# A change to a kernel

A Trainium2 kernel in raw Bass. Each change is traced through the code before it is run; then its result is given, and at the end why.

## The inputs

From the reference program:

~~~python
kernel_name = 'mk_gnn_resnorm_d2_gnn_r8_8b49ae'
~~~

The reference program's inputs, by name, type and shape:

~~~text
x: float32 [12500, 64]
src: int32 [400000]
dst: int32 [400000]
edge_attr_32: float32 [400000, 32]
L0_gnn_W1n: float32 [64, 128]
L0_gnn_b1n: float32 [128]
L0_gnn_W2n: float32 [128, 64]
L0_gnn_b2n: float32 [64]
L0_gnn_W1e: float32 [32, 64]
L0_gnn_b1e: float32 [64]
L0_gnn_W2e: float32 [64, 64]
L0_gnn_b2e: float32 [64]
L0_gnn_res_w: float32 [1]
L0_gnn_dp_scale: float32 [1]
L0_gnn_gamma: float32 [64]
L0_gnn_beta: float32 [64]
L1_gnn_W: float32 [64, 64]
L1_gnn_b: float32 [64]
~~~

## The kernel

This version passes the check below. Parts that the changes do not touch are left out, as marked.

~~~python
import concourse.bass as bass
from concourse import mybir
from contextlib import ExitStack
def gnn_two_layers(nc, x, src, dst, edge_attr, W1n, b1n, W2n, b2n, W1e, b1e, W2e, b2e,
                   res_w, dp_scale, gamma, beta, W, b, out):
    f32, i32, bf16 = mybir.dt.float32, mybir.dt.int32, mybir.dt.bfloat16
    ALU, ACT, AX = mybir.AluOpType, mybir.ActivationFunctionType, mybir.AxisListType
    P = 128
    N, D = x.shape
    E, DE = edge_attr.shape
    HN = W1n.shape[1]
    EPS = 1e-5
    SLOPE = 0.1
    K = 25
    GE = K * P
    G = E // GE
    assert G * GE == E and HN == P and D == 64 and DE == 32
    B = -(-N // P)
    NL = N - (B - 1) * P
    R = D + 2
    Q = 4
    S = -(-K // Q)
    W_OF = [min(Q, K - Q * s) for s in range(S)]
    BIAS = 2 * S
# ... lines 25 to 31 stand in the diff
            return ctx.enter_context(nc.sbuf_tensor(name, shape, dt))
        def sem(name):
            return ctx.enter_context(nc.semaphore(name))
# ... lines 35 to 65 stand in the diff
        upper_f = sb("upper_f", [P, P])
        counts_T = sb("counts_T", [P, P])
        ones_b = sb("ones_b", [P, P], bf16)
        zeros_b = sb("zeros_b", [1, 512], bf16)
        assert (Q + 1) * B <= 512
        ones_f = sb("ones_f", [1, P])
        w1n = sb("w1n", [P, 2, P])
        w2n = sb("w2n", [P, D])
        b1n_c = sb("b1n_c", [P, 1])
        b2n_r = sb("b2n_r", [1, D])
# ... lines 76 to 82 stand in the diff
        gam = sb("gam", [P, D])
        bet = sb("bet", [P, D])
        scl = sb("scl", [P, 2])
        scale = sb("scale", [P, 1])
        mean = sb("mean", [P, BP])
# ... lines 88 to 102 stand in the diff
        s_wzero = sem("weight_tiles_zeroed")
        s_load = sem("weights_loaded")
# ... lines 105 to 108 left out
        s_rngd = sem("ranges_made")
        s_rngst = sem("ranges_stored")
        s_rngld = [sem("dst_ranges_loaded"), sem("src_ranges_loaded")]
# ... lines 112 to 120 left out
        s_ea = [sem(f"edge_features_in{q}") for q in range(2)]
        s_idx = [sem(f"src_indices_in{q}") for q in range(2)]
        s_ix6 = sem("dst_indices_copied")
        s_tp = sem("edge_transposed")
        s_tc = sem("edge_transpose_copied")
        s_l1 = sem("edge_layer1_done")
# ... lines 127 to 132 stand in the diff
        s_hist = sem("buckets_counted")
        s_total = sem("bucket_totals_ready")
# ... lines 135 to 142 stand in the diff
        s_m4 = [sem(f"node_marks{i}") for i in range(S)]
        s_u4 = [sem(f"node_marks_used{i}") for i in range(S)]
# ... lines 145 to 147 left out
        s_ob4 = sem("buckets_marked_again")
        s_pa = sem("ranks_ready")
        s_pl = sem("places_of_blocks_added")
        s_run = sem("next_places_advanced")
        s_pm = sem("ranks_picked")
        s_pr = sem("positions_summed")
        s_pi = sem("positions_rounded")
# ... lines 155 to 157 left out
        s_free5 = sem("stage5_group_summed")
        s_g2 = sem("hop_rows_made")
        s_g2st = sem("hop_rows_stored")
        s_rows6 = [sem(f"hop_rows_gathered{q}") for q in range(2)]
        s_free6 = sem("stage6_group_summed")
# ... lines 163 to 166 left out
        s_hT = sem("h2_transposed")
        s_hTs = sem("h2_transpose_copied")
        s_lin = sem("last_product_done")
        s_res = sem("residual_added")
        s_fin = sem("output_made")
        s_out = sem("output_stored")
# ... lines 173 to 179 stand in the diff
        def step(g, s):
            return g * S + s
        def through(n):
# ... lines 183 to 188 stand in the diff
            for i in range(apart):
                body(i, 2 * i, 0)
# ... lines 191 to 196 left out
        def over_groups(e, body, apart=0):
            over(e, G, body, apart)
# ... lines 199 to 246 stand in the diff
        @block.sync
        def _(e):
            e.dma_start(dst_g[0:G, :], dst.rearrange("(g e) -> g e", e=GE)).then_inc(s_dg, 16)
# ... lines 250 to 252 left out
            e.dma_start(X[0:NL, B - 1, :], x[(B - 1) * P:N, :]).then_inc(s_xld, 16)
            for i_sb, i_dr in ((src_i, src), (dst_i, dst)):
# ... lines 255 to 265 stand in the diff
                slot = ea[:, q, 0:4, :].rearrange("p k f -> p (k f)").rearrange("p (b f) -> p b f", b=2)
                if isinstance(j, int) and j == NP - 1:
# ... lines 268 to 311 left out
        def _(e):
            e.memset(ident[:, :], 0.0).then_inc(s_fill, 1)
            e.memset(upper_f[:, :], 1.0).then_inc(s_fill, 1)
            e.memset(ones_b[:, :], 1.0).then_inc(s_fill, 1)
            e.memset(zeros_b[:, :], 0.0)
            e.memset(ones_f[:, :], 1.0)
            for q in range(2):
# ... lines 319 to 325 stand in the diff
            e.iota(thr[:, 1:2], [[0, 1]], base=GE - 1, channel_multiplier=GE, **lanes)
            e.wait_ge(s_fill, 3)
            e.affine_select(out=ident[:, :], in_=ident[:, :], compare_op=ALU.not_equal, fill=1.0,
                            base=0, pattern=[[-1, P]], channel_multiplier=1)
            e.affine_select(out=upper[:, :], in_=ones_b[:, :], compare_op=ALU.is_gt, fill=0.0,
                            base=0, pattern=[[1, P]], channel_multiplier=-1)
# ... lines 332 to 366 left out
        @block.scalar
        def _(e):
# ... lines 369 to 375 stand in the diff
                     (gam[:, :], row_of(gamma, P)), (bet[:, :], row_of(beta, P)),
                     (scl[:, 0:1], row_of(dp_scale, P)), (scl[:, 1:2], row_of(res_w, P))]
# ... lines 378 to 380 left out
            for to, of in loads:
                e.dma_start(to, of).then_inc(s_load, 16)
# ... lines 383 to 385 left out
            def node_copies(i, j, q):
                e.wait_ge(s_xT, pair_through(j))
                e.wait_ge(s_n1, pair_through(j - 2))
                nc.scalar.activation(eaT[:, q, :], bank[0][:, q * P:(q + 1) * P],
                                     ACT.Copy).then_inc(s_xTs, 1)
                e.wait_ge(s_n1, pair_through(j))
                e.wait_ge(s_nl, pair_through(j - 2))
                nc.scalar.activation(hb[:, q, :], bank[1 + q][:, 0:2 * P], ACT.Identity,
                                     bias=b1n_c[:, :]).then_inc(s_nb, 1)
# ... lines 395 to 416 stand in the diff
                nc.scalar.activation(std[:, :], var[:, :], ACT.Sqrt).then_inc(s_dev, 1)
            for n in range(3):
                deviation(n)
            e.sem_inc(s_rec, 1)
            def rows_out(i, g, q):
                if not isinstance(i, int) or i > 0:
                    e.wait_ge(s_sc[q], i * (16 * K))
# ... lines 424 to 444 left out
            def h2_copies(i, j, q):
                e.wait_ge(s_hT, pair_through(j))
                e.wait_ge(s_lin, pair_through(j - 2))
                nc.scalar.activation(eaT[:, q, :], bank[0][:, q * P:(q + 1) * P],
                                     ACT.Copy).then_inc(s_hTs, 1)
            over(e, NP, h2_copies)
# ... lines 451 to 465 stand in the diff
            e.wait_ge(s_load, 16 * N_LOADS)
            def node_network(i, j, q):
                e.wait_ge(s_xr[q], (i + 1) * 16 if not (isinstance(j, int) and j == NP - 1) else (i + 2) * 16)
# ... lines 469 to 480 left out
                for h in range(2):
                    o = bank[3 + q][:, h * D:(h + 1) * D]
                    nc.tensor.matmul(o, ones_f[:, :], b2n_r[:, :], start=True, stop=False)
                    mm = nc.tensor.matmul(o, hl[:, q, h * P:(h + 1) * P], w2n[:, :], start=False, stop=True)
# ... lines 485 to 549 stand in the diff
                e.wait_ge(s_rec, g + 1)
                for c in range(4):
                    nc.tensor.matmul(bank[c][:, :], ones_b[0:1, :], zeros_b[:, :], start=True, stop=False)
# ... lines 553 to 558 stand in the diff
                            mm = nc.tensor.matmul(bank[k // 8][:, (k % 8) * D:(k % 8 + 1) * D], OH[:, k, :],
                                                  U[:, bass.ds(blk, 1), :].rearrange("p a f -> p (a f)"),
                                                  start=False, stop=False)
                        mm.then_inc(s_u4[s], 1)
                    e.reg_add(seen4, seen4, 1)
                for c in range(4):
                    mm = nc.tensor.matmul(bank[c][:, :], ones_b[0:1, :], zeros_b[:, :], start=False, stop=True)
                mm.then_inc(s_sel, 1)
                for s in range(S):
# ... lines 568 to 592 stand in the diff
            e.wait_ge(s_wTs, 1)
            def last_product(i, j, q):
                e.wait_ge(s_h2, pair_through(j))
                e.wait_ge(s_hTs, pair_through(j - 2))
                nc.tensor.transpose(bank[0][:, q * P:(q + 1) * P],
                                    hb[:, q, 0:P], ident[:, :]).then_inc(s_hT, 1)
# ... lines 599 to 605 left out
                mm.then_inc(s_lin, 1)
            over(e, NP, last_product)
        @block.vector
        def _(e):
            done = [0]
            def link(ins):
# ... lines 612 to 620 stand in the diff
                e.sem_inc(s_of, n)
            for v in (v2, v5, v6):
                e.sem_inc(v.added, 1)
# ... lines 624 to 628 left out
            nc.vector.memset(ea[:, :, :, :], 0.0).then_inc(s_wzero, 1)
            e.wait_ge(s_dg, 16)
# ... lines 631 to 638 stand in the diff
                e.wait_ge(s_n2, pair_through(j - 2))
                nc.vector.scalar_tensor_tensor(out=hl[:, q, :], in0=hb[:, q, :], scalar=SLOPE,
                                               in1=hb[:, q, :], op0=ALU.mult, op1=ALU.max).then_inc(s_nl, 1)
                e.wait_ge(s_n2, pair_through(j))
                nc.vector.tensor_copy(U[:, bass.ds(j * 2, 2), :],
# ... lines 644 to 684 stand in the diff
            def norm(t, to, squares, n):
# ... lines 686 to 706 left out
            link(nc.vector.tensor_tensor(U[:, :, :], U[:, :, :], bet[:, :].unsqueeze(1).to_broadcast(wide), ALU.add))
# ... lines 708 to 725 stand in the diff
                by_tile = dst_row[:, q, :].rearrange("p (e k) -> p k e", k=K)
# ... lines 727 to 732 stand in the diff
                                                node_id[:, bass.ds(blk, 1)], None,
                                                ALU.is_equal).then_inc(s_m4[s], 1)
                    e.reg_add(seen4, seen4, 1)
# ... lines 736 to 763 stand in the diff
            over_groups(e, marks_and_places)
            e.wait_ge(s_rngld[1], 16)
            def keep_and_mark(i, g, q):
                e.wait_ge(s_m[q], (i + 1) * 16)
                nc.vector.tensor_copy(src_cols(g).unsqueeze(2), msg[:, q, :, D:D + 1].bitcast(i32))
# ... lines 769 to 787 stand in the diff
                h2 = hb[:, q, 0:P].rearrange("p (b f) -> p b f", f=D)
                e.wait_ge(s_hT, pair_through(j - 2))
                nc.vector.tensor_tensor(h2, H[:, pair, :], U[:, pair, :], ALU.add).then_inc(s_ha, 1)
                e.wait_ge(s_ha, j + 1)
                nc.vector.tensor_tensor(h2, h2, dinv[:, pair].unsqueeze(2).to_broadcast([P, 2, D]),
                                        ALU.mult).then_inc(s_h2, 1)
# ... lines 794 to 818 left out
~~~

## The check

Each version is built for the chip and then run in the instruction-level simulator with its race detector on. The run must end, and the outputs must be finite and agree with the reference within bounds. A version can fail by a data race, a semaphore race, a deadlock, NaN or inf, wrong values, a read of memory that it has not written, or a refusal by the build. The simulator fills memory that was never written with NaN and refuses most reads of bytes that still belong to an earlier tile. The race detector takes semaphore waits and drains, with what follows from them, as order. Queue order serves between TensorE's matmuls and transposes, except in the row-tile case below; on another engine it does not order a compute instruction's write after an earlier compute instruction's read, whatever the distance. It also counts as data races, when nothing orders them, two engines on one PSUM bank and 32-partition quadrant, reads included; two matmuls from different row tiles of one tiling mode into one bank and quadrant; and two Pool instructions in which different Q7 cores both read or both write the same 16 partitions, the cores being counted from each operand's start partition. A wait on an engine's compute instruction covers its earlier compute instructions. Most reads of SBUF or PSUM bytes last written under another tensor's name are refused, padding included.

## Change 1, to the kernel above

~~~diff
--- before.py
+++ after.py
@@ -25,7 +25,7 @@
     BP = B
     NP = B // 2
     assert B % 2 == 0 and NP % 2 == 1
-    assert B * Q <= 512
+    assert B * Q <= 512 and S == 7 and G % 2 == 1 and B < 128
     ctx = ExitStack()
     with ctx:
         def sb(name, shape, dt=f32):
@@ -35,31 +35,32 @@
         node_rows = nc.dram_tensor("node_rows", [BP * P, D], f32).ap()
         hop_rows = nc.dram_tensor("hop_rows", [BP * P, D], f32).ap()
         sorted_rows = nc.dram_tensor("sorted_rows", [E, R], f32).ap()
-        range_dram = nc.dram_tensor("range_dram", [4, P], i32).ap()
+        range_dram = nc.dram_tensor("range_dram", [2, P], i32).ap()
         X = sb("X", [P, BP, D])
-        TAB_W = max(B * (D + 1), 2 * GE)
+        TAB_W = max((B + 1) * (D + 1), 2 * GE)
         tab = sb("tab", [P, TAB_W])
         agg0 = tab[:, 0:B * (D + 1)].rearrange("p (b f) -> p b f", f=D + 1)
         dst_row = tab[:, 0:2 * GE].bitcast(i32).rearrange("p (q e) -> p q e", q=2)
         U = sb("U", [P, BP, D])
-        H = sb("H", [P, BP, D])
+        H_all = sb("H", [P, B + 1, D])
+        H = H_all[:, 0:B, :]
         src_i = sb("src_i", [P, G, K], i32)
         dst_i = sb("dst_i", [P, G, K], i32)
         ea = sb("ea", [P, 2, K, DE])
-        eaT = sb("eaT", [P, 2, P])
-        hb = sb("hb", [P, 2, 2 * P])
-        hl = sb("hl", [P, 2, 2 * P])
+        eaT = sb("eaT", [P, 4, P])
+        hb = sb("hb", [P, 4, 2 * P])
+        hl = sb("hl", [P, 4, 2 * P])
         rows = sb("rows", [P, 2, K, D])
         msg = sb("msg", [P, 2, K, R])
         OH = sb("OH", [P, K, P])
-        ob = sb("ob", [P, 2, Q, B], bf16)
-        rank_w = sb("rank_w", [P, Q, B])
+        ob = sb("ob", [P, 3, Q, B], bf16)
+        rank_w = sb("rank_w", [P, 3, Q, B])
         idx = sb("idx", [P, 2, K], i32)
         bucket = sb("bucket", [P, 2, K], i32)
         pos_f = sb("pos_f", [P, 2, K])
         pos_i = sb("pos_i", [P, 2, K], i32)
         iota_n = sb("iota_n", [P, P])
-        block0 = sb("block0", [P, BP])
+        block0 = sb("block0", [P, B + 1])
         node_id = sb("node_id", [P, BP])
         ident = sb("ident", [P, P])
         upper = sb("upper", [P, P], bf16)
@@ -76,7 +77,9 @@
         w1e = sb("w1e", [P, 2, P])
         w2e = sb("w2e", [P, 2, D])
         b1e_c = sb("b1e_c", [P, 1])
-        b2e_r = sb("b2e_r", [1, D])
+        b2e_f = sb("b2e_f", [3, D])
+        b2e_p = sb("b2e_p", [3, 3, D], bf16)
+        b2e_3 = sb("b2e_3", [3, D], bf16)
         w_sb = sb("w_sb", [D, 2, D])
         wT = sb("wT", [P, 2, D])
         b_r = sb("b_r", [1, D])
@@ -88,15 +91,15 @@
         var = sb("var", [P, BP])
         std = sb("std", [P, BP])
         dinv = sb("dinv", [P, BP])
-        count_b = sb("count_b", [P, B])
-        base_b = sb("base_b", [P, B])
+        place = sb("place", [P, 2, B])
         thr = sb("thr", [P, 2])
         cmp_w = sb("cmp_w", [P, 2, B])
         rng_f = sb("rng_f", [P, 2])
         rng_i = sb("rng_i", [P, 2], i32)
         dst_g = OH[:, :, :].rearrange("p k e -> p (k e)").bitcast(i32)
-        rng_d = sb("rng_d", [1, 4, P], i32)
-        bank = [ctx.enter_context(nc.psum_tensor(f"bank{i}", [P, 512], f32)) for i in range(8)]
+        rng_d = sb("rng_d", [1, 2, P], i32)
+        bank = [ctx.enter_context(nc.psum_tensor(f"bank{i}", [P, 512], f32)) for i in range(6)]
+        sums = ctx.enter_context(nc.psum_tensor("sums", [P, 2, 512], f32))
         s_turn = {k: sem(f"{k}_turns") for k in ("sync", "gpsimd", "vector")}
         s_fill = sem("fills_landed")
         s_const = sem("constants_made")
@@ -127,6 +130,7 @@
         s_eb = sem("edge_bias_done")
         s_lk = sem("edge_leaky_done")
         s_l2 = sem("edge_layer2_done")
+        s_b3 = sem("edge_bias_parts_made")
         s_msg = sem("messages_made")
         s_bk = sem("bucket_ids_made")
         s_ob = sem("buckets_marked")
@@ -135,8 +139,7 @@
         s_rows = [[sem(f"rows_gathered{q}_{s}") for s in range(S)] for q in range(2)]
         s_var = sem("variance_made")
         s_dev = sem("deviation_made")
-        s_cT = sem("counts_transposed")
-        s_cTs = sem("counts_transpose_copied")
+        s_cT = sem("counts_spread")
         s_bases = sem("bases_summed")
         s_g1 = sem("stage3_done")
         s_row = [sem(f"dst_row_in{q}") for q in range(2)]
@@ -173,7 +176,7 @@
         class Visits:
             def __init__(self, tag):
                 self.marks = [sem(f"{tag}_marks{s}") for s in range(S)]
-                self.summed = [sem(f"{tag}_summed{s}") for s in range(S)]
+                self.used = [sem(f"{tag}_used{s}") for s in range(S)]
                 self.added = sem(f"{tag}_added")
         v2, v5, v6 = Visits("dst"), Visits("src1"), Visits("src2")
         block = ctx.enter_context(nc.Block())
@@ -183,6 +186,16 @@
             return n + (1 + BIAS)
         def before(g, s):
             return step(g, s) - (1 if s == 0 else 2)
+        def before4(g, s):
+            return step(g, s) - (4 if s >= 4 else 7 if s == 3 else 3)
+        def hidden(s):
+            return bank[1 + s % 2]
+        def edge_out(s):
+            return bank[3 + s % 2]
+        def ahead(g, q, s):
+            if s < S:
+                return g, q, s
+            return None if isinstance(g, int) and g == G - 1 else (g + 1, 1 - q, s - S)
         def tiles(s):
             return slice(Q * s, Q * s + W_OF[s])
         def over(e, count, body, apart=0):
@@ -199,48 +212,72 @@
         def pair_through(j):
             return j + 3
         def block_range(e, g, which):
-            lo = e.value_load(rng_d[0:1, which, bass.ds(g, 1)], min_val=0, max_val=B - 1)
-            hi = e.value_load(rng_d[0:1, which + 1, bass.ds(g, 1)], min_val=0, max_val=B - 1)
-            return lo, hi
+            both = e.value_load(rng_d[0:1, which, bass.ds(g, 1)], min_val=0, max_val=257 * (B - 1))
+            return (e.snap(both & 255, min_val=0, max_val=B - 1),
+                    e.snap(both >> 8, min_val=0, max_val=B - 1))
         N_LOADS = 21
         src_flat = src_i[:, :, :].rearrange("p g k -> p (g k)")
         dst_flat = dst_i[:, :, :].rearrange("p g k -> p (g k)")
-        H_flat = H[:, :, :].rearrange("p b f -> p (b f)")
+        H_flat = H_all[:, :, :].rearrange("p b f -> p (b f)")
         def src_cols(g):
             return src_flat[:, bass.ds(g * K, K)]
         def dst_cols(g):
             return dst_flat[:, bass.ds(g * K, K)]
-        def mark_and_add(e, v, seen, g, which, ids, table, width):
+        def a_block(value):
+            return nc.s_assert_within(value, 0, B - 1, skip_runtime_bounds_check_because=
+                                      "the ranges hold block numbers of the nodes of edges")
+        def mark_and_add(e, v, regs, g, q, which, ids, table, width):
+            seen, last_blk, last_row = regs
             lo, hi = block_range(e, g, which)
-            with e.Fori(lo, hi + 1) as blk:
+            with e.Fori(lo, hi + 1, 2) as blk:
                 n = e.snap(seen)
-                for s in range(S):
-                    w = W_OF[s]
-                    e.wait_ge(v.summed[s], n + 1)
-                    nc.vector.scalar_tensor_tensor(
-                        out=OH[:, tiles(s), :],
-                        in0=ids[:, bass.ds(g * K + Q * s, w)].unsqueeze(2).to_broadcast([P, w, P]),
-                        scalar=block0[:, bass.ds(blk, 1)],
-                        in1=iota_n[:, :].unsqueeze(1).to_broadcast([P, w, P]),
-                        op0=ALU.subtract, op1=ALU.is_equal).then_inc(v.marks[s], 1)
-                e.wait_ge(v.summed[S - 1], n + 2)
-                e.wait_ge(v.added, n + 1)
-                part = table[:, bass.ds(blk * width, width)]
-                nc.vector.tensor_tensor(part, part, bank[5][:, 0:width], ALU.add).then_inc(v.added, 1)
+                blk = a_block(blk)
+                for half in range(2):
+                    for s in range(S):
+                        w = W_OF[s]
+                        e.wait_ge(v.used[s], n * 2 + (half + 1))
+                        nc.vector.scalar_tensor_tensor(
+                            out=OH[:, tiles(s), :],
+                            in0=ids[:, bass.ds(g * K + Q * s, w)].unsqueeze(2).to_broadcast([P, w, P]),
+                            scalar=block0[:, bass.ds(blk + half, 1)],
+                            in1=iota_n[:, :].unsqueeze(1).to_broadcast([P, w, P]),
+                            op0=ALU.subtract, op1=ALU.is_equal).then_inc(v.marks[s], 1)
+                    if half == 0:
+                        add_last(e, v, n, last_blk, last_row, table, width)
+                e.reg_mov(last_row, q)
+                e.reg_mov(last_blk, blk)
                 e.reg_add(seen, seen, 1)
-        def sum_by_node(e, v, seen, g, which, data):
+        def add_last(e, v, n, last_blk, last_row, table, width):
+            first = e.snap(last_blk, min_val=0, max_val=B - 1) * width
+            row = sums[:, bass.ds(e.snap(last_row, min_val=0, max_val=1), 1), 0:2 * width]
+            e.wait_ge(v.used[S - 1], n * 2 + 1)
+            e.wait_ge(v.added, n + 1)
+            part = table[:, bass.ds(first, 2 * width)]
+            nc.vector.tensor_tensor(part, part, row.rearrange("p a f -> p (a f)"), ALU.add)\
+                .then_inc(v.added, 1)
+        def sum_by_node(e, v, regs, g, q, which, data):
+            seen, free = regs
             lo, hi = block_range(e, g, which)
             width = data.shape[2]
-            with e.Fori(lo, hi + 1) as blk:
+            e.reg_add(free, seen, 1)
+            with e.Fori(lo, hi + 1, 2):
                 n = e.snap(seen)
-                e.wait_ge(v.added, n + 1)
-                for s in range(S):
-                    e.wait_ge(v.marks[s], n + 1)
-                    for k in range(Q * s, Q * s + W_OF[s]):
-                        mm = nc.tensor.matmul(bank[5][:, 0:width], OH[:, k, :], data[:, k, :],
-                                              start=(k == 0), stop=(k == K - 1))
-                    mm.then_inc(v.summed[s], 1)
+                e.wait_ge(v.added, e.snap(free))
+                for half in range(2):
+                    for s in range(S):
+                        e.wait_ge(v.marks[s], n * 2 + (half + 1))
+                        for k in range(Q * s, Q * s + W_OF[s]):
+                            mm = nc.tensor.matmul(sums[:, q, half * width:(half + 1) * width],
+                                                  OH[:, k, :], data[:, k, :],
+                                                  start=(k == 0), stop=(k == K - 1))
+                        mm.then_inc(v.used[s], 1)
                 e.reg_add(seen, seen, 1)
+                e.reg_add(free, seen, 2)
+        def open_sums(e, v, width):
+            for s in range(S - 1):
+                e.sem_inc(v.used[s], 1)
+            nc.tensor.matmul(sums[:, 1, 0:2 * width], ones_b[0:1, :], zeros_b[:, 0:2 * width],
+                             start=True, stop=True).then_inc(v.used[S - 1], 1)
         def row_of(v, n):
             return v.rearrange("(a n) -> a n", a=1) if n is None else \
                 v.rearrange("(a n) -> a n", a=1).to_broadcast([n, v.shape[0]])
@@ -255,11 +292,10 @@
                 e.dma_start(i_sb[:, :, :], i_dr.rearrange("(g p k) -> p g k", p=P, k=K)).then_inc(s_ids, 16)
             def spread_ranges(n):
                 e.wait_ge(s_rngd, n + 1)
-                e.dma_start(range_dram[2 * n:2 * n + 2, 0:G].rearrange("a g -> g a"), rng_i[0:G, :],
-                            allow_slow_non_contiguous=True).then_inc(s_rngst, 16)
+                e.dma_start(range_dram[n:n + 1, 0:G].rearrange("a g -> g a"), rng_i[0:G, 0:1])\
+                    .then_inc(s_rngst, 16)
                 e.wait_ge(s_rngst, 16 * (n + 1))
-                e.dma_start(rng_d[0:1, 2 * n:2 * n + 2, 0:G],
-                            range_dram[2 * n:2 * n + 2, 0:G].unsqueeze(0)).then_inc(s_rngld[n], 16)
+                e.dma_start(rng_d[0:1, n, 0:G], range_dram[n:n + 1, 0:G]).then_inc(s_rngld[n], 16)
             spread_ranges(0)
             def load_pair(i, j, q):
                 e.wait_ge(s_xT, pair_through(j - 2))
@@ -319,7 +355,7 @@
                 e.memset(msg[:, q, :, :], 1.0)
             small = dict(channel_multiplier=0, allow_small_or_imprecise_dtypes=True)
             e.iota(iota_n[:, :], [[1, P]], base=0, **small)
-            e.iota(block0[:, :], [[P, B]], base=0, **small)
+            e.iota(block0[:, :], [[P, B + 1]], base=0, **small)
             lanes = dict(allow_small_or_imprecise_dtypes=True)
             e.iota(node_id[:, :], [[P, B]], base=0, channel_multiplier=1, **lanes)
             e.iota(thr[:, 0:1], [[0, 1]], base=0, channel_multiplier=GE, **lanes)
@@ -369,7 +405,7 @@
             e.wait_ge(s_wzero, 1)
             loads = [(w1n[0:D, 0, :], W1n), (w1n[D:P, 1, :], W1n), (w2n[:, :], W2n),
                      (b1n_c[:, :], b1n.rearrange("(n a) -> n a", a=1)), (b2n_r[:, :], row_of(b2n, None)),
-                     (w2e[0:D, 0, :], W2e), (w2e[D:P, 1, :], W2e), (b2e_r[:, :], row_of(b2e, None)),
+                     (w2e[0:D, 0, :], W2e), (w2e[D:P, 1, :], W2e), (b2e_f[:, :], row_of(b2e, 3)),
                      (b1e_c[0:D, :], b1e.rearrange("(n a) -> n a", a=1)),
                      (b1e_c[D:P, :], b1e.rearrange("(n a) -> n a", a=1)),
                      (w_sb[:, 0, :], W), (w_sb[:, 1, :], W), (b_r[:, :], row_of(b, None)),
@@ -395,22 +431,28 @@
             over(e, NP, node_copies)
             e.sem_inc(s_tc, BIAS)
             e.sem_inc(s_eb, BIAS)
+            def copy_transpose(g, s):
+                w = W_OF[s] * DE
+                e.wait_ge(s_tp, through(step(g, s)))
+                e.wait_ge(s_l1, through(before4(g, s)))
+                nc.scalar.activation(eaT[0:w, s % 4, :], bank[0][0:w, 0:P], ACT.Copy).then_inc(s_tc, 1)
+            def add_bias(g, s):
+                parts, cols = (P, 2 * P) if W_OF[s] == Q else (D, P)
+                e.wait_ge(s_l1, through(step(g, s)))
+                e.wait_ge(s_lk, through(before4(g, s)))
+                nc.scalar.activation(hb[0:parts, s % 4, 0:cols], hidden(s)[0:parts, 0:cols],
+                                     ACT.Identity, bias=b1e_c[0:parts, :]).then_inc(s_eb, 1)
+            copy_transpose(0, 0)
+            copy_transpose(0, 1)
+            add_bias(0, 0)
+            copy_transpose(0, 2)
+            add_bias(0, 1)
             def edge_copies(i, g, q):
-                def copy_transpose(s):
-                    w = W_OF[s] * DE
-                    e.wait_ge(s_tp, through(step(g, s)))
-                    e.wait_ge(s_l1, through(before(g, s)))
-                    nc.scalar.activation(eaT[0:w, s % 2, :], bank[0][0:w, (s % 2) * P:(s % 2 + 1) * P],
-                                         ACT.Copy).then_inc(s_tc, 1)
-                copy_transpose(0)
                 for s in range(S):
-                    if s + 1 < S:
-                        copy_transpose(s + 1)
-                    parts, cols = (P, 2 * P) if W_OF[s] == Q else (D, P)
-                    e.wait_ge(s_l1, through(step(g, s)))
-                    e.wait_ge(s_lk, through(before(g, s)))
-                    nc.scalar.activation(hb[0:parts, s % 2, 0:cols], bank[1 + s % 2][0:parts, 0:cols],
-                                         ACT.Identity, bias=b1e_c[0:parts, :]).then_inc(s_eb, 1)
+                    if (t := ahead(g, q, s + 3)) is not None:
+                        copy_transpose(t[0], t[2])
+                    if (t := ahead(g, q, s + 2)) is not None:
+                        add_bias(t[0], t[2])
             over_groups(e, edge_copies)
             def deviation(n):
                 e.wait_ge(s_var, n + 1)
@@ -451,15 +493,14 @@
             deviation(3)
         @block.tensor
         def _(e):
-            seen, seen4, seen5, seen6 = (e.alloc_register(f"pe_visits{n}") for n in (2, 4, 5, 6))
-            for r in (seen, seen4, seen5, seen6):
+            regs2, regs5, regs6 = ([e.alloc_register(f"pe_{name}{n}") for name in ("seen", "free")]
+                                   for n in (2, 5, 6))
+            seen4 = e.alloc_register("pe_seen4")
+            for r in (regs2[0], regs5[0], regs6[0], seen4):
                 e.reg_mov(r, 0)
             for s_of, n in ((s_xT, 2), (s_n1, 2), (s_n2, 2), (s_tp, BIAS), (s_l1, BIAS), (s_l2, BIAS),
                             (s_hist, BIAS), (s_pa, BIAS), (s_hT, 2), (s_lin, 2)):
                 e.sem_inc(s_of, n)
-            for v in (v2, v5, v6):
-                for s in range(S):
-                    e.sem_inc(v.summed[s], 1)
             for s in range(S):
                 e.sem_inc(s_u4[s], 1)
             e.wait_ge(s_const, 1)
@@ -485,65 +526,69 @@
                 mm.then_inc(s_n2, 1)
             over(e, NP, node_network)
             e.wait_ge(s_rngld[0], 16)
-            nc.tensor.matmul(bank[6][:, 0:B], ones_b[0:1, :], zeros_b[:, 0:B], start=True, stop=False)
+            open_sums(e, v2, D + 1)
+            nc.tensor.matmul(bank[5][0:B, 0:1], ones_b[0:1, 0:B], zeros_b[:, 0:1], start=True, stop=False)
+            def transpose(g, q, s):
+                w = W_OF[s] * DE
+                e.wait_ge(s_tc, through(step(g, s) - 1))
+                nc.tensor.transpose(bank[0][0:w, 0:P],
+                                    ea[:, q, tiles(s), :].rearrange("p k f -> p (k f)"), ident[:, :])\
+                    .then_inc(s_tp, 1)
+            def layer1(g, s):
+                e.wait_ge(s_tc, through(step(g, s)))
+                e.wait_ge(s_eb, through(before(g, s)))
+                o = hidden(s)
+                if W_OF[s] == Q:
+                    for h in range(2):
+                        mm = nc.tensor.matmul(o[:, h * P:(h + 1) * P], w1e[:, h, :], eaT[:, s % 4, :],
+                                              start=True, stop=True)
+                else:
+                    mm = nc.tensor.matmul(o[0:D, 0:P], w1e[0:DE, 0, 0:D], eaT[0:DE, s % 4, :],
+                                          start=True, stop=True)
+                mm.then_inc(s_l1, 1)
+            def layer2(g, s):
+                w = W_OF[s]
+                e.wait_ge(s_lk, through(step(g, s)))
+                e.wait_ge(s_msg, through(before(g, s)))
+                o = edge_out(s)
+                nc.tensor.matmul(o[:, 0:w * D], ones_b[0:3, :],
+                                 b2e_3[:, :].unsqueeze(1).to_broadcast([3, w, D]), start=True, stop=False)
+                if w == Q:
+                    for h in range(2):
+                        mm = nc.tensor.matmul(o[:, h * P:(h + 1) * P], hl[:, s % 4, h * P:(h + 1) * P],
+                                              w2e[:, :, :].rearrange("p t f -> p (t f)"),
+                                              start=False, stop=(h == 1))
+                else:
+                    mm = nc.tensor.matmul(o[:, 0:D], hl[0:D, s % 4, 0:P], w2e[0:D, 0, :],
+                                          start=False, stop=True)
+                mm.then_inc(s_l2, 1)
+            e.wait_ge(s_b3, 1)
+            e.wait_ge(s_ea[0], 16)
+            transpose(0, 0, 0)
+            transpose(0, 0, 1)
+            layer1(0, 0)
+            transpose(0, 0, 2)
+            layer1(0, 1)
             def edge_network(i, g, q):
-                def transpose(s):
-                    w = W_OF[s] * DE
-                    e.wait_ge(s_tc, through(before(g, s)))
-                    nc.tensor.transpose(bank[0][0:w, (s % 2) * P:(s % 2 + 1) * P],
-                                        ea[:, q, tiles(s), :].rearrange("p k f -> p (k f)"), ident[:, :])\
-                        .then_inc(s_tp, 1)
-                def layer1(s):
-                    e.wait_ge(s_tc, through(step(g, s)))
-                    e.wait_ge(s_eb, through(before(g, s)))
-                    o = bank[1 + s % 2]
-                    if W_OF[s] == Q:
-                        for h in range(2):
-                            mm = nc.tensor.matmul(o[:, h * P:(h + 1) * P], w1e[:, h, :], eaT[:, s % 2, :],
-                                                  start=True, stop=True)
-                    else:
-                        mm = nc.tensor.matmul(o[0:D, 0:P], w1e[0:DE, 0, 0:D], eaT[0:DE, s % 2, :],
-                                              start=True, stop=True)
-                    mm.then_inc(s_l1, 1)
-                def layer2(s):
-                    w = W_OF[s]
-                    e.wait_ge(s_lk, through(step(g, s)))
-                    e.wait_ge(s_msg, through(before(g, s)))
-                    o = bank[3 + s % 2]
-                    nc.tensor.matmul(o[:, 0:w * D], ones_f[:, :],
-                                     b2e_r[:, :].unsqueeze(1).to_broadcast([1, w, D]), start=True, stop=False)
-                    if w == Q:
-                        for h in range(2):
-                            mm = nc.tensor.matmul(o[:, h * P:(h + 1) * P], hl[:, s % 2, h * P:(h + 1) * P],
-                                                  w2e[:, :, :].rearrange("p t f -> p (t f)"),
-                                                  start=False, stop=(h == 1))
-                    else:
-                        mm = nc.tensor.matmul(o[:, 0:D], hl[0:D, s % 2, 0:P], w2e[0:D, 0, :],
-                                              start=False, stop=True)
-                    mm.then_inc(s_l2, 1)
-                e.wait_ge(s_ea[q], (i + 1) * 16)
-                transpose(0)
-                layer1(0)
-                transpose(1)
                 for s in range(S):
-                    if s + 1 < S:
-                        layer1(s + 1)
-                    if s + 2 < S:
-                        transpose(s + 2)
-                    layer2(s)
+                    if (t := ahead(g, q, s + 3)) is not None:
+                        if t[2] == 0:
+                            e.wait_ge(s_ea[1 - q], (i + 1 + q) * 16)
+                        transpose(*t)
+                    if (t := ahead(g, q, s + 2)) is not None:
+                        layer1(t[0], t[2])
+                    layer2(g, s)
                     e.wait_ge(s_ob, through(step(g, s)))
                     for k in range(W_OF[s]):
-                        mm = nc.tensor.matmul(bank[6][:, 0:B], ones_b[:, :], ob[:, s % 2, k, :],
+                        mm = nc.tensor.matmul(bank[5][0:B, 0:1], ob[:, s % 2, k, :], ones_b[:, 0:1],
                                               start=False, stop=False)
                     mm.then_inc(s_hist, 1)
-                sum_by_node(e, v2, seen, g, 0, msg[:, q, :, 0:D + 1])
+                sum_by_node(e, v2, regs2, g, q, 0, msg[:, q, :, 0:D + 1])
             over_groups(e, edge_network)
-            nc.tensor.matmul(bank[6][:, 0:B], ones_b[0:1, :], zeros_b[:, 0:B], start=False, stop=True)\
+            nc.tensor.matmul(bank[5][0:B, 0:1], ones_b[0:1, 0:B], zeros_b[:, 0:1], start=False, stop=True)\
                 .then_inc(s_total, 1)
             e.wait_ge(s_cT, 1)
-            nc.tensor.transpose(bank[7][0:B, 0:P], count_b[:, :], ident[:, :]).then_inc(s_cT, 1)
-            e.wait_ge(s_cTs, 1)
-            nc.tensor.matmul(bank[6][:, 0:B], counts_T[0:B, :], upper_f[0:B, 0:B], start=True, stop=True)\
+            nc.tensor.matmul(bank[4][:, 0:B], counts_T[0:B, :], upper_f[0:B, 0:B], start=True, stop=True)\
                 .then_inc(s_bases, 1)
             e.wait_ge(s_g1, 1)
             def select_rows(i, g, q):
@@ -553,6 +598,7 @@
                 lo, hi = block_range(e, g, 0)
                 with e.Fori(lo, hi + 1) as blk:
                     n = e.snap(seen4)
+                    blk = a_block(blk)
                     for s in range(S):
                         e.wait_ge(s_m4[s], n + 1)
                         for k in range(Q * s, Q * s + W_OF[s]):
@@ -568,25 +614,28 @@
                     w = W_OF[s]
                     rank = bank[4 + s % 2][:, 0:(Q + 1) * B].rearrange("p (k b) -> p k b", b=B)
                     e.wait_ge(s_ob4, through(step(g, s)))
-                    e.wait_ge(s_run, through(before(g, s)))
+                    e.wait_ge(s_pl, through(before(g, s)))
                     nc.tensor.matmul(rank[:, 0:w + 1, :], ones_b[0:1, :], zeros_b[:, 0:(w + 1) * B],
                                      start=True, stop=False)
                     for k in range(w):
-                        nc.tensor.matmul(rank[:, k, :], upper[:, :], ob[:, s % 2, k, :],
+                        nc.tensor.matmul(rank[:, k, :], upper[:, :], ob[:, s % 3, k, :],
                                          start=False, stop=False)
                         n = w - k
                         mm = nc.tensor.matmul(rank[:, k + 1:w + 1, :], ones_b[:, :],
-                                              ob[:, s % 2, k:k + 1, :].to_broadcast([P, n, B]),
+                                              ob[:, s % 3, k:k + 1, :].to_broadcast([P, n, B]),
                                               start=False, stop=(k == w - 1))
                     mm.then_inc(s_pa, 1)
             over_groups(e, select_rows)
             e.wait_ge(s_rngld[1], 16)
+            open_sums(e, v5, D)
             def sum_sorted(i, g, q):
-                sum_by_node(e, v5, seen5, g, 2, msg[:, q, :, 0:D])
+                sum_by_node(e, v5, regs5, g, q, 1, msg[:, q, :, 0:D])
             over_groups(e, sum_sorted)
+            e.wait_ge(s_g2, 1)
+            open_sums(e, v6, D)
             def sum_hop(i, g, q):
                 e.wait_ge(s_rows6[q], (i + 1) * (16 * K))
-                sum_by_node(e, v6, seen6, g, 2, rows[:, q, :, :])
+                sum_by_node(e, v6, regs6, g, q, 1, rows[:, q, :, :])
             over_groups(e, sum_hop)
             nc.tensor.transpose(bank[3][:, 0:D], w_sb[:, :, :].rearrange("p a f -> p (a f)"),
                                 ident[0:D, 0:D]).then_inc(s_wT, 1)
@@ -612,9 +661,18 @@
                 done[0] += 1
                 ins.then_inc(s_dv, 1)
                 e.wait_ge(s_dv, done[0])
-            seen, seen4, seen5, seen6 = (e.alloc_register(f"dve_visits{n}") for n in (2, 4, 5, 6))
-            for r in (seen, seen4, seen5, seen6):
+            regs2, regs5, regs6 = ([e.alloc_register(f"dve_{name}{n}") for name in ("seen", "blk", "row")]
+                                   for n in (2, 5, 6))
+            seen4 = e.alloc_register("dve_seen4")
+            for r in (*regs2[:2], *regs5[:2], *regs6[:2], seen4):
                 e.reg_mov(r, 0)
+            for r in (regs2[2], regs5[2], regs6[2]):
+                e.reg_mov(r, 1)
+            def pack_ranges(low_high):
+                link(nc.vector.scalar_tensor_tensor(
+                    out=rng_f[0:G, 0:1], in0=low_high[0:G, 1:2], scalar=256.0, in1=low_high[0:G, 0:1],
+                    op0=ALU.mult, op1=ALU.add))
+                nc.vector.tensor_copy(rng_i[0:G, 0:1], rng_f[0:G, 0:1]).then_inc(s_rngd, 1)
             for s_of, n in ((s_nl, 2), (s_nc, 2), (s_lk, BIAS), (s_msg, BIAS), (s_ob, BIAS), (s_ob4, BIAS),
                             (s_pl, BIAS), (s_run, BIAS), (s_pm, BIAS), (s_pr, BIAS), (s_pi, 2), (s_free5, 2), (s_free6, 2),
                             (s_h2, 2), (s_res, 2)):
@@ -631,8 +689,8 @@
             link(nc.vector.tensor_reduce(rng_f[0:G, 0:1], dst_g[0:G, :], AX.X, ALU.min))
             link(nc.vector.tensor_reduce(rng_f[0:G, 1:2], dst_g[0:G, :], AX.X, ALU.max))
             link(nc.vector.tensor_copy(rng_i[0:G, :], rng_f[0:G, :]))
-            nc.vector.tensor_scalar(rng_i[0:G, :], rng_i[0:G, :], 7, None, ALU.arith_shift_right)\
-                .then_inc(s_rngd, 1)
+            link(nc.vector.tensor_scalar(rng_i[0:G, :], rng_i[0:G, :], 7, None, ALU.arith_shift_right))
+            pack_ranges(rng_i)
             link(nc.vector.memset(tab[:, :], 0.0))
             def node_values(i, j, q):
                 e.wait_ge(s_nb, pair_through(j))
@@ -644,41 +702,56 @@
                                       bank[3 + q][:, 0:2 * D].rearrange("p (b f) -> p b f", f=D))\
                     .then_inc(s_nc, 1)
             over(e, NP, node_values)
+            e.wait_ge(s_load, 16 * N_LOADS)
+            e.wait_ge(s_const, 1)
+            for part in range(3):
+                link(nc.vector.tensor_copy(b2e_p[:, part, :], b2e_f[:, :]))
+                link(nc.vector.tensor_tensor(b2e_f[:, :], b2e_f[:, :], b2e_p[:, part, :], ALU.subtract))
+            link(nc.vector.tensor_scalar(b2e_3[:, :], b2e_p[:, 0, :], ident[0:3, 0:1], None, ALU.mult))
+            for part in range(1, 3):
+                link(nc.vector.scalar_tensor_tensor(
+                    out=b2e_3[:, :], in0=b2e_p[:, part, :], scalar=ident[0:3, part:part + 1],
+                    in1=b2e_3[:, :], op0=ALU.mult, op1=ALU.add))
+            e.sem_inc(s_b3, 1)
             e.wait_ge(s_ids, 32)
-            e.wait_ge(s_const, 1)
             e.wait_ge(s_rngld[0], 16)
-            def mark_buckets(s, q, signal):
+            def mark_buckets(s, q, signal, depth=2):
                 w = W_OF[s]
-                nc.vector.tensor_tensor(ob[:, s % 2, 0:w, :],
+                nc.vector.tensor_tensor(ob[:, s % depth, 0:w, :],
                                         bucket[:, q, tiles(s)].unsqueeze(2).to_broadcast([P, w, B]),
                                         iota_n[:, 0:B].unsqueeze(1).to_broadcast([P, w, B]),
                                         ALU.is_equal).then_inc(signal, 1)
+            def leaky(g, s):
+                parts, cols = (P, 2 * P) if W_OF[s] == Q else (D, P)
+                e.wait_ge(s_eb, through(step(g, s)))
+                e.wait_ge(s_l2, through(before4(g, s)))
+                nc.vector.scalar_tensor_tensor(
+                    out=hl[0:parts, s % 4, 0:cols], in0=hb[0:parts, s % 4, 0:cols], scalar=SLOPE,
+                    in1=hb[0:parts, s % 4, 0:cols], op0=ALU.mult, op1=ALU.max).then_inc(s_lk, 1)
+            leaky(0, 0)
             def messages(i, g, q):
-                def leaky(s):
-                    parts, cols = (P, 2 * P) if W_OF[s] == Q else (D, P)
-                    e.wait_ge(s_eb, through(step(g, s)))
-                    e.wait_ge(s_l2, through(before(g, s)))
-                    nc.vector.scalar_tensor_tensor(
-                        out=hl[0:parts, s % 2, 0:cols], in0=hb[0:parts, s % 2, 0:cols], scalar=SLOPE,
-                        in1=hb[0:parts, s % 2, 0:cols], op0=ALU.mult, op1=ALU.max).then_inc(s_lk, 1)
+                def message(s):
+                    w = W_OF[s]
+                    e.wait_ge(s_l2, through(step(g, s)))
+                    e.wait_ge(s_rows[q][s], (i + 1) * (16 * w))
+                    nc.vector.tensor_tensor(msg[:, q, tiles(s), 0:D],
+                                            edge_out(s)[:, 0:w * D].rearrange("p (k f) -> p k f", f=D),
+                                            rows[:, q, tiles(s), :], ALU.mult).then_inc(s_msg, 1)
                 nc.vector.tensor_scalar(bucket[:, q, :], src_cols(g), 7, None,
                                         ALU.arith_shift_right).then_inc(s_bk, 1)
                 e.wait_ge(s_bk, g + 1)
-                leaky(0)
                 for s in range(S):
-                    w = W_OF[s]
-                    if s + 1 < S:
-                        leaky(s + 1)
+                    if (t := ahead(g, q, s + 1)) is not None:
+                        leaky(t[0], t[2])
                     e.wait_ge(s_hist, through(before(g, s)))
                     mark_buckets(s, q, s_ob)
-                    e.wait_ge(s_l2, through(step(g, s)))
-                    e.wait_ge(s_rows[q][s], (i + 1) * (16 * w))
-                    nc.vector.tensor_tensor(msg[:, q, tiles(s), 0:D],
-                                            bank[3 + s % 2][:, 0:w * D].rearrange("p (k f) -> p k f", f=D),
-                                            rows[:, q, tiles(s), :], ALU.mult).then_inc(s_msg, 1)
-                mark_and_add(e, v2, seen, g, 0, dst_flat, tab, D + 1)
+                    if s > 0:
+                        message(s - 1)
+                message(S - 1)
+                mark_and_add(e, v2, regs2, g, q, 0, dst_flat, tab, D + 1)
             over_groups(e, messages)
-            e.wait_ge(v2.added, e.snap(seen) + 1)
+            add_last(e, v2, e.snap(regs2[0]), regs2[1], regs2[2], tab, D + 1)
+            e.wait_ge(v2.added, e.snap(regs2[0]) + 2)
             wide = [P, B, D]
             def spread(t):
                 return t.unsqueeze(2).to_broadcast(wide)
@@ -708,18 +781,16 @@
             link(nc.vector.tensor_tensor(U[:, :, :], U[:, :, :], X[:, :, :], ALU.add))
             norm(U[:, :, :], X[:, :, :], H[:, :, :], 2)
             nc.vector.tensor_tensor(U[:, :, :], X[:, :, :], spread(dinv[:, :]), ALU.mult)
-            nc.vector.memset(H[:, :, :], 0.0)
+            nc.vector.memset(H_all[:, :, :], 0.0)
             e.wait_ge(s_total, 1)
-            nc.vector.tensor_copy(count_b[:, :], bank[6][:, 0:B]).then_inc(s_cT, 1)
-            e.wait_ge(s_cT, 2)
-            nc.vector.tensor_copy(counts_T[0:B, :], bank[7][0:B, 0:P]).then_inc(s_cTs, 1)
+            nc.vector.tensor_copy(counts_T[0:B, :], bank[5][0:B, 0:1].to_broadcast([B, P])).then_inc(s_cT, 1)
             e.wait_ge(s_bases, 1)
-            link(nc.vector.tensor_copy(base_b[:, :], bank[6][:, 0:B]))
+            link(nc.vector.tensor_copy(place[:, 0, :], bank[4][:, 0:B]))
             for a in range(2):
-                link(nc.vector.tensor_scalar(cmp_w[0:G, a, 0:B - 1], base_b[0:G, 1:B], thr[0:G, a:a + 1],
+                link(nc.vector.tensor_scalar(cmp_w[0:G, a, 0:B - 1], place[0:G, 0, 1:B], thr[0:G, a:a + 1],
                                              None, ALU.is_le))
             link(nc.vector.tensor_reduce(rng_f[0:G, :], cmp_w[0:G, :, 0:B - 1], AX.X, ALU.add))
-            nc.vector.tensor_copy(rng_i[0:G, :], rng_f[0:G, :]).then_inc(s_rngd, 1)
+            pack_ranges(rng_f)
             e.sem_inc(s_g1, 1)
             def marks_and_places(i, g, q):
                 e.wait_ge(s_row[q], (i + 1) * 16)
@@ -727,6 +798,7 @@
                 lo, hi = block_range(e, g, 0)
                 with e.Fori(lo, hi + 1) as blk:
                     n = e.snap(seen4)
+                    blk = a_block(blk)
                     for s in range(S):
                         e.wait_ge(s_u4[s], n + 1)
                         nc.vector.tensor_scalar(OH[:, tiles(s), :], by_tile[:, tiles(s), :],
@@ -736,28 +808,39 @@
                 nc.vector.tensor_scalar(bucket[:, q, :], src_cols(g), 7, None,
                                         ALU.arith_shift_right).then_inc(s_bk4, 1)
                 e.wait_ge(s_bk4, g + 1)
-                e.wait_ge(s_pa, through(before(g, 0)))
-                mark_buckets(0, q, s_ob4)
-                for s in range(S):
+                e.wait_ge(s_pr, through(step(g, 0) - 1))
+                mark_buckets(0, q, s_ob4, 3)
+                def add_places(s):
                     w = W_OF[s]
-                    if s + 1 < S:
-                        e.wait_ge(s_pa, through(before(g, s + 1)))
-                        mark_buckets(s + 1, q, s_ob4)
                     rank = bank[4 + s % 2][:, 0:(Q + 1) * B].rearrange("p (k b) -> p k b", b=B)
+                    now, after = place[:, (q + s) % 2, :], place[:, (q + s + 1) % 2, :]
                     e.wait_ge(s_pa, through(step(g, s)))
                     e.wait_ge(s_run, through(step(g, s) - 1))
-                    e.wait_ge(s_pr, through(step(g, s) - 1))
-                    nc.vector.tensor_tensor(rank_w[:, 0:w, :], rank[:, 0:w, :],
-                                            base_b[:, :].unsqueeze(1).to_broadcast([P, w, B]),
+                    e.wait_ge(s_pl, through(step(g, s) - 1))
+                    nc.vector.tensor_tensor(after, now, rank[:, w, :], ALU.add).then_inc(s_run, 1)
+                    e.wait_ge(s_pr, through(step(g, s) - 3))
+                    nc.vector.tensor_tensor(rank_w[:, s % 3, 0:w, :], rank[:, 0:w, :],
+                                            now.unsqueeze(1).to_broadcast([P, w, B]),
                                             ALU.add).then_inc(s_pl, 1)
+                def pick_place(s):
+                    r = rank_w[:, s % 3, 0:W_OF[s], :]
                     e.wait_ge(s_pl, through(step(g, s)))
-                    nc.vector.tensor_tensor(base_b[:, :], base_b[:, :], rank[:, w, :],
-                                            ALU.add).then_inc(s_run, 1)
-                    nc.vector.tensor_tensor(rank_w[:, 0:w, :], rank_w[:, 0:w, :], ob[:, s % 2, 0:w, :],
-                                            ALU.mult).then_inc(s_pm, 1)
+                    nc.vector.tensor_tensor(r, r, ob[:, s % 3, 0:W_OF[s], :], ALU.mult).then_inc(s_pm, 1)
+                def sum_place(s):
                     e.wait_ge(s_pm, through(step(g, s)))
-                    nc.vector.tensor_reduce(pos_f[:, q, tiles(s)], rank_w[:, 0:w, :], AX.X, ALU.add)\
-                        .then_inc(s_pr, 1)
+                    nc.vector.tensor_reduce(pos_f[:, q, tiles(s)], rank_w[:, s % 3, 0:W_OF[s], :], AX.X,
+                                            ALU.add).then_inc(s_pr, 1)
+                for s in range(S + 2):
+                    if s < S:
+                        add_places(s)
+                    if s + 1 < S:
+                        if s + 1 >= 3:
+                            e.wait_ge(s_pm, through(step(g, s + 1) - 3))
+                        mark_buckets(s + 1, q, s_ob4, 3)
+                    if 1 <= s <= S:
+                        pick_place(s - 1)
+                    if s >= 2:
+                        sum_place(s - 2)
                 e.wait_ge(s_pr, through(step(g, S - 1)))
                 e.wait_ge(s_rec, g + 2)
                 nc.vector.tensor_copy(pos_i[:, q, :], pos_f[:, q, :]).then_inc(s_pi, 1)
@@ -769,19 +852,21 @@
                 nc.vector.tensor_copy(dst_cols(g).unsqueeze(2), msg[:, q, :, D + 1:R].bitcast(i32))\
                     .then_inc(s_srt, 1)
                 e.wait_ge(s_srt, g + 1)
-                mark_and_add(e, v5, seen5, g, 2, src_flat, H_flat, D)
+                mark_and_add(e, v5, regs5, g, q, 1, src_flat, H_flat, D)
                 e.sem_inc(s_free5, 1)
             over_groups(e, keep_and_mark)
-            e.wait_ge(v5.added, e.snap(seen5) + 1)
+            add_last(e, v5, e.snap(regs5[0]), regs5[1], regs5[2], H_flat, D)
+            e.wait_ge(v5.added, e.snap(regs5[0]) + 2)
             link(nc.vector.tensor_tensor(H[:, :, :], H[:, :, :], U[:, :, :], ALU.add))
             link(nc.vector.tensor_tensor(H[:, :, :], H[:, :, :], spread(dinv[:, :]), ALU.mult))
             link(nc.vector.tensor_tensor(U[:, :, :], H[:, :, :], spread(dinv[:, :]), ALU.mult))
-            nc.vector.memset(H[:, :, :], 0.0).then_inc(s_g2, 1)
+            nc.vector.memset(H_all[:, :, :], 0.0).then_inc(s_g2, 1)
             def mark_hop(i, g, q):
-                mark_and_add(e, v6, seen6, g, 2, src_flat, H_flat, D)
+                mark_and_add(e, v6, regs6, g, q, 1, src_flat, H_flat, D)
                 e.sem_inc(s_free6, 1)
             over_groups(e, mark_hop)
-            e.wait_ge(v6.added, e.snap(seen6) + 1)
+            add_last(e, v6, e.snap(regs6[0]), regs6[1], regs6[2], H_flat, D)
+            e.wait_ge(v6.added, e.snap(regs6[0]) + 2)
             e.sem_inc(s_turn["vector"], 1)
             def h2_and_residual(i, j, q):
                 pair = bass.ds(j * 2, 2)
~~~

### Trace

1. The hunks in order.
 - Asserts S == 7, G odd, B < 128. `range_dram` and `rng_d` shrink to 2 rows. `tab` and `H_all` gain a block B.
 - `eaT`, `hb`, `hl` get 4 slots, `ob` and `rank_w` 3. `block0` gets B+1 columns. `b2e_f/p/3`, `place` and `sums` (2 banks) are new, and `bank` shrinks to 6.
 - Semaphores: `s_b3` is added, `s_cTs` dropped, and `summed` becomes `used`.
 - Block ranges are packed as lo + 256·hi. `mark_and_add` and `sum_by_node` take two blocks a trip, with the add one trip late.
 - ScalarE, TensorE and VectorE edge pipelines run up to three steps ahead across groups.
 - The histogram becomes a column in `bank[5]`. The place pipeline uses `place[2]`. `b2e` is split into three bf16 parts.

2. PSUM: six banks plus `sums` of 4096 bytes per partition make 8 banks. `sums[:, q, half*width:...]` with width 65 reaches column 130 and stays inside one bank. No space fault.

3. Does starting half 1 spoil half 0? Its k == 0 matmul clears the bank's written bits, but half 0 has stopped accumulating and its data stays. Half 1 writes its own columns: first overwrite, then accumulate. Closed.

4. Visit counts. TensorE `open_sums` raises `used[0..5]` by 1 and `used[6]` by its matmul. In trip n=0, half 0, VectorE waits `used[s] >= 1`, marks, then TensorE waits `marks >= 1`. Half 1 waits `used >= 2`, which follows half 0's matmuls. For n=1, half 0 needs 3: 1 plus two halves. The counts agree.

5. `add_last` at n=0 reads `sums[:,1]`, the zeros from `open_sums`, under `used[6] >= 1`. It adds zero to block 0 (`last_blk` 0, `last_row` 1) with `added >= 1`, giving 2. At n it waits `used[6] >= 2n+1`, which means trip n-1 is complete, and adds its result. `added` becomes n+2.

6. Can TensorE overwrite a row still being read? The first trip of a group waits `added >= seen+1`, so adds through trip n-2 are done. The unadded trip n-1 belongs to the previous group and sits in row 1-q, while this one writes row q. Row q's last user was added earlier. Later trips in the group wait `free = seen+2`, with seen already incremented: trip n waits `n+2`, so trip n-1 has been added. That add comes after half 0's marks on VectorE, and `add_last` at trip n needs from TensorE only `used[6] >= 2n+1`. VectorE's half 0 marks at trip n need `used[s] >= 2n+1`, also given by trip n-1. No cycle.

7. Bank collision: VectorE reads row 1-q while TensorE writes row q, in different banks. For G odd the last group has q=0. At the first group q=0, the pending row is 1, the opened one. `open_sums` for v5 writes row 1 after stage 2. Is VectorE still reading row 1? The last v2 add reads row 0, and earlier ones precede `s_g1`. For v6, TensorE waits `s_g2`, after v5's final add. Before v5, stage 4 has passed. Closed.

8. Bounds: lo to hi step 2 gives blk up to hi ≤ B-1, and blk+1 ≤ B. `block0` has B+1 columns, filled by an iota of B+1. `table` reaches (B+1)·width, covered by `TAB_W` and `H_all`. Block B nodes match no edge, so zero is added. An overlap block hi+1 may match indices outside [lo,hi]? The range covers all of the group's ids, so none match. The register `last_blk` copy of blk is taken before `reg_add`. Closed.

9. Packed range: 256·hi+lo is below 2^24 and exact. `rng_f` is written by VectorE from `rng_i` with link. In call 2 `low_high` is `rng_f` with output `rng_f[:,0:1]` aliasing in1 elementwise. `rng_i[:,0:1]` is rewritten by call 2 while `spread_ranges(0)` may have read it: range 0 loading was awaited through `s_rngld[0]`. `range_dram` is [2,P] with row n. In stages 5 and 6 `which` is 1. `thr` serves as before.

10. Edge ramp: the prologue is transposes 0,1, layer1 0, transpose 2, layer1 1. Transpose t waits `s_tc >= through(t-1)`, so the single `bank[0]` was copied. Biases: BIAS=14, `through(n)=n+15`, so step n complete gives BIAS+n+1. Copy t waits `s_tp` through t and `s_l1` through `before4`. Slots are s%4: s=4,5,6 share with s-4, which is step−4. s=3's previous user is s=3 a group earlier, step−7. s=0 was last used by s=4 (step−3), s=1 by 5 (−3), s=2 by 6 (−3). All match.

11. Bank parity: `hidden(s)` is 1+s%2. Layer1 waits `s_eb` through `before`: s=0 follows s=6 in the same bank, −1; others −2, with s=1 following s=5 (−3). Layer 1(g+1,0) is issued at s=5, waiting `s_eb` of (g,6), whose copy ScalarE issues at its s=4, needing layer1(g,6), issued at s=4. No cycle. add_bias(g+1,0) is ScalarE s=5, waiting `s_lk` through step−3 = (g,4). VectorE issues leaky(4) at s=3, which needs `s_l2` step(g,0). Fine.

12. Column ranges for s=6: one tile, so `eaT[0:32]`, `hb[0:64, 2, 0:128]`. Slots are then rewritten fully at s=2. Full reads follow full writes. `hidden` full writes precede full reads too.

13. layer2 at s waits `s_lk(s)` and `s_msg` through `before`. Message(s-1) on VectorE follows `mark_buckets(s)`, which waits `s_hist` through step−2, or −1 at s=0. At TensorE step s: layer2(s) needs msg(s-2), issued at VectorE s-1, after leaky(s) and mark(s-1). leaky(s) waits `s_eb(s)`. mark(s-1) waits hist(s-3). Fine. TensorE hist(s) waits ob(s), VectorE mark at s, after leaky(s+1). leaky(s+1) needs bias s+1, which needs layer1(s+1), issued earlier, and `s_l2` through s+1-4. Fine. At s=0: layer2(g,0) waits msg(g-1,6), issued before `mark_and_add`. Fine.

14. Cross-group at s=6: VectorE leaky(g+1,0) waits `s_eb(g+1,0)` and `s_l2` through (g,4), then mark 6. TensorE at s=6 issues layer1(g+1,1), waiting `s_tc` (g+1,1) and `s_eb` through step(g+1,1)−2=(g,6). Transpose(g+1,2) waits `s_tc(g+1,1)`. The copy (g+1,1) is ScalarE s=5. ScalarE at s=5 then adds bias (g+1,0), and needs layer1(g+1,0), TensorE s=5. TensorE s=5 first issues transpose(g+1,1), waiting copy(g+1,0), ScalarE s=4. Consistent.

15. Ea waits: `s_ea[1-q] >= (i+1+q)*16`. For q=0, the next group has q=1, trip i, 16(i+1). For q=1, the next is q=0, trip i+1, 16(i+2). The final trailing group g=G-1 (int) stops via `ahead`. The edge-feature loader gates buffer reuse on unprinted lines: it must reload `ea[:, q]` for g+2 after transposes (g,6), issued at s=3 of g. If it waits on `s_tp` or `s_l1` of group g it is safe.

16. Does `ahead` return None too early? `over` handles the tail as an int g; G odd makes the last one g=G-1 with q=0. If an apart body passed an int G-1 only there, it is fine.

17. b2e parts: `ones_b[0:3,:]` bf16 by `b2e_3` bf16 [3,w,D] matches dtype. `b2e_f` is loaded on 3 partitions; row r of `b2e_3` is part r, chosen by `ident` columns. Three bf16 parts hold about 24 bits. Mixing a bf16 matmul and fp32 matmuls in one group is legal, as separate instructions. Scalars `ident[0:3,...]` come after `s_const`. `s_b3` by `sem_inc` follows link's wait, so it is ordered.
 `node_network` still used `b2n_r` and `ones_f`. N_LOADS stays 21.

18. Histogram: out [B,1], lhsT `ob[:, s%2, k, :]` [P,B], rhs `ones_b[:,0:1]`, accumulated in `bank[5]` with start only once. Nothing else writes `bank[5]` meanwhile. `counts_T` becomes counts spread over P, and its product with `upper_f` gives bases on all partitions in `bank[4]`. `bank[4]`'s last reader, message s=5, precedes on VectorE and `s_cT`. The source [B,1] broadcast to [B,P] is legal. B<128.

19. `place`: step parity q+s. Group g has 7 steps, so g+1 starts with parity (1-q)+0, and the previous end wrote (q+7)%2 = (1-q)%2. They match. G's first q=0 reads `place[0]`. `after` at step t overwrites what step t-1's rank add read, covered by `s_pl` through t-1. `now` needs `s_run` t-1. Rank bank reuse: TensorE waits `s_pl` only, but `s_run` precedes `s_pl` on VectorE, and a wait covers earlier instructions. Closed.

20. `ob` with 3 slots: marking s+1 ≥ 3 waits `s_pm` for s-2, issued as pick_place at iteration s-1. TensorE's reads of that slot were through `s_pa(s-2)`, awaited in add_places. For slot 0 next group: `s_pr` through (g-1,6). Marks 1 and 2 follow that. `rank_w` slot s%3 waits `s_pr` through step−3: at s=3, sum_place(0) was issued at iteration 2. At s=0, −3 is (g-1,4), but slot 0 was last used by s=6; the `s_pr` wait for mark 0 already covers it. The `bucket[:, q]` and first-trip biases clear.

21. Stage 4's clearing matmuls on `bank[0..3]` wait on `s_rec`, and `bank[4]`'s bases are read before `s_g1`. `bank[5]` counts are read before `s_cT`. Closed.

22. Weighing: the riskiest access is TensorE's write to `sums[:, q]` beside the late add, closed by `e.wait_ge(v.added, e.snap(free))` and the row alternation. Remaining doubt lies with the unprinted loaders and with the register expressions at build. The forecast is that the version passes.

Verdict before the run: it passes the check (chance of passing: 71 in 100).

### Result

The version failed with a data race.

~~~text
RaceCondition: Single-core race (core 0)
WRITE(msg) without proper synchronization with prior op READ(msg) which is PE instruction #29024, but this WRITE is only synchronized with PE instructions through #29023. The current op is SDMA packets on HWDGE queue of SP (qSPDynamicHW) engines 0,1,2,3,4,5,6,7,8,9,10,11,12,13,14,15 (#437 on engine 0).
Prior Instruction I-2774 :  PE Matmult wait:S[src1_marks0]>=R[PE_tmp_2771] out=[dt.float32@sums_set+64:[[1024, 128], [1, 64]]] in=[dt.float32@msg_set:[[3300, 128], [1, 64]], dt.float32@OH_set:[[3200, 128], [1, 128]]] start_tensor_calc=True stop_tensor_calc=False tile_size=(128, 128) tile_position=(0, 0) 
Current Instruction I-200 :  SP DMACopy out=[dt.float32@msg_set:[[3300, 128], [1, 1650]], R64[SP_bcreg0_lo:SP_bcreg0_hi]] in=[dt.float32@sorted_rows_set:R[SP_tmp_198][[1650, 128], [1, 1650]], R64[SP_bcreg0_lo:SP_bcreg0_hi]] queue=qSPDynamicHW mode=Copy oob_is_err=True cce_op=AluOpType.bypass single_packet=False ant_dge_precooked=True  update:S[sorted_rows_in0]+=16
~~~

## Trying a fix

The message sets the SP DMA that refills `msg` from `sorted_rows` against a PE matmul reading `msg`. That matmul, #29024, waits on `src1_marks0` and writes `sums` at +64 with start set: stage 5, half 1, k == 0. Order reaches only #29023, the last matmul of half 0. The refill likely waits on `s_free5`, which VectorE raises after `mark_and_add`. The old loop ended by waiting `v.summed[S - 1] >= n + 2`, so PE was done with the trip. The change adds one trip late: the last wait, before half 1's last marks, is `used[6] >= 2n+2`, which covers half 0 only. A repair must order `s_free5` after all 2·seen half blocks, so after `used[6] >= 2*seen + 1`. Waiting just before the signal leaves the late add alone. `s_free6` guards `rows` likewise and has the same slip. Stage 2 does not: `message` waits for `s_l2`, which follows the sums on PE.

~~~diff
--- before.py
+++ after.py
@@ -854,4 +854,5 @@
                 e.wait_ge(s_srt, g + 1)
                 mark_and_add(e, v5, regs5, g, q, 1, src_flat, H_flat, D)
+                e.wait_ge(v5.used[S - 1], e.snap(regs5[0]) * 2 + 1)
                 e.sem_inc(s_free5, 1)
             over_groups(e, keep_and_mark)
@@ -864,4 +865,5 @@
             def mark_hop(i, g, q):
                 mark_and_add(e, v6, regs6, g, q, 1, src_flat, H_flat, D)
+                e.wait_ge(v6.used[S - 1], e.snap(regs6[0]) * 2 + 1)
                 e.sem_inc(s_free6, 1)
             over_groups(e, mark_hop)
~~~

Each new wait counts the opening matmul plus two halves per trip, so the free signal follows PE's last read of `msg` or `rows`. No cycle arises: all marks of the trip are issued, and the add that PE's `free` asks for came after half 0's marks. Later increments of `used[6]` need marks issued after the wait. Register expressions repeat the form in `add_last`. What remains is a hidden fault in stages 5, 6 or the unprinted tail. Chance of passing: 84 in 100.

The patched version passed the check.

The run confirms that the new waits remove the reported race and build without deadlock; the patched version was not run on a chip. It cures the fault. It gives up an overlap: VectorE can no longer begin the next group's copies and marks while half 1 is still being summed. The `s_free6` hunk was not tested alone. That the refills wait on these signals is read from names, since the loaders are left out. TensorE could also wait on `used[S - 1]` after `sum_by_node` and raise the signal there; that form was not run.

## Why change 1 failed

A signal that frees a buffer must be ordered after the last read of that buffer. Here the race detector's rule and the code decide it: a wait covers an engine's instructions only up to the one it counted. Before the change, the end-of-trip wait for the add also protected the matmul inputs. Deferring the add removed that protection. A chip could be harmed as well, since the DMA may overwrite `msg` while half 1 reads it.

The trace in hindsight. No step visited `e.sem_inc(s_free5, 1)` or `e.sem_inc(s_free6, 1)`, which stand as context lines after the changed `mark_and_add` calls. Step 6 asked whether the `sums` rows are safe, but not about the matmul inputs `msg[:, q, :, 0:D]` and `rows[:, q, :, :]`. Step 1 recorded the late add without following the removed wait to what relied on it.

Step 4 already had the numbers: in trip n=0, half 1 waits for `used >= 2`, which proves half 0 only, and the next trip's half 0 needs 3. After a group's last trip nothing on VectorE waited for that next count before the free increment. The patched version supplies it.

Step 22 called the write to `sums` the riskiest access. That one was ordered; the reuse of the inputs was not examined.

To carry over. When an accumulate is deferred by one loop trip, list every signal issued after the loop and check that the remaining waits still cover the last matmul reading each input buffer it frees.
